# A change to a kernel

A Trainium2 kernel in raw Bass. Each change is traced through the code before it is run; then its result is given, and at the end why.

## The inputs

From the reference program:

~~~python
kernel_name = 'mk_xattn_ffn_d1_seqx_r2_6088c4'
~~~

The reference program's inputs, by name, type and shape:

~~~text
x: float32 [2, 2048, 512]
ctx_1024: float32 [2, 128, 512]
mask_Bx1xSxS2_fk0: float32 [2, 1, 2048, 128]
L0_xattn_wq_w: float32 [512, 512]
L0_xattn_wq_b: float32 [512]
L0_xattn_wk_w: float32 [512, 512]
L0_xattn_wk_b: float32 [512]
L0_xattn_wv_w: float32 [512, 512]
L0_xattn_wv_b: float32 [512]
L0_xattn_wo_w: float32 [512, 512]
L0_xattn_wo_b: float32 [512]
L0_ffn_w_freq_real: float32 [512, 512]
L0_ffn_w_freq_imag: float32 [512, 512]
L0_ffn_bias: float32 [512]
~~~

## The kernel

This version passes the check below. Parts that the changes do not touch are left out, as marked.

~~~python
from contextlib import ExitStack
import concourse.bass as bass
from concourse import mybir
ALU = mybir.AluOpType
ACT = mybir.ActivationFunctionType
AX = mybir.AxisListType
F32 = mybir.dt.float32
F32R = mybir.dt.float32r
F16 = mybir.dt.float16
D = 512
NB = 2
S = 2048
KEYS = 128
CH = 256
NC = NB * S // CH
NS = 4 * NC
V0, V1 = 2, NS + 16
NEG = 1e9
MASK_SCALE = 1e-9 / 32.0 ** 0.5 / 8.0
EPS = 1e-5
NX = 7
NM = 4
NT = 2
NZ = 3
NO = 8
SQ = 8.0
SO = 16.0
def plan():
    fills, slots, held = [], {}, []
    lead = [("CT", 0), ("CT", 1), ("K", 0), ("K", 1), ("ST", 0), ("W1", 0), ("Q", 0, 0), ("Q", 0, 1), ("S", 0),
            ("Q", 0, 2), ("Q", 0, 3), ("S", 1), ("ST", 1), ("Q", 1, 0), ("Q", 1, 1), ("Q", 1, 2), ("S", 2),
            ("Q", 1, 3)]
    front = []
    for f in lead:
        if f[0] == "S":
            front += [("S", f[1], 0), ("S", f[1], 1)]
        else:
# ... lines 38 to 71 left out
def stats_slot(c, t):
    return 4 * (c - 4) + 2 + t
def small_slot(c):
    return 2 if c == 3 else 4 * (c - 3)
def hi_slot(c):
    return 2 if c == 3 else 5 if c == 4 else 4 * (c - 3)
def lo_slot(c):
    return 3 if c == 3 else 4 * (c - 3) + 2
def bo_slot(c):
    return c + 5 if c < 5 else 4 * (c - 3) + 3
def build(nc, x, xt, ctx_in, mask, wq, bq, wk, bk, wv, bv, wo, bo, lparts, tables, bf, eye, sums, pick, out):
    fills, front, slots = plan()
    at = {f: n for n, f in enumerate(fills)}
    with ExitStack() as stack:
        def sem(name):
            return stack.enter_context(nc.semaphore(name))
        base = 16512
        top = nc.sbuf_usable_end
        stack.enter_context(nc.sbuf_tensor("arena", [128, (top - base) // 4 - 16], F32))
        pos = [base]
        def sb(name, shape, dt, where=None):
            n = 2 if dt == F16 else 4
            for s in shape[1:]:
                n *= s
            n = (n + 31) // 32 * 32
            a = pos[0] if where is None else where
            if where is None:
                pos[0] += n
            assert a + n <= top, (name, a + n, top)
            return nc.alloc_sbuf_tensor_at(name, shape, dt, offset=a), a
        xs, _ = sb("xs", [128, NX, 2, D], F32)
        xtr, _ = sb("xtr", [128, NT, 4, CH], F32)
        xth, _ = sb("xth", [128, 2, 4, CH], F16)
        xtl, _ = sb("xtl", [128, 2, 4, CH], F16)
        srow, _ = sb("srow", [128, 2, CH], F16)
        wz, _ = sb("wz", [128, D], F16)
        stok, _ = sb("stok", [128, 2, 2, 128], F32)
        wqh, _ = sb("wqh", [128, 4, D], F16)
        wql, _ = sb("wql", [128, 4, D], F16)
        woh, _ = sb("woh", [128, 4, D], F16)
        wol, _ = sb("wol", [128, 4, D], F16)
        qh, _ = sb("qh", [128, 2, 4, CH], F16)
        ql, _ = sb("ql", [128, 2, 4, CH], F16)
        qs0, a_qs = sb("qs0", [128, 4, 4, CH], F16)
        qs1, _ = sb("qs1", [128, 4, 4, CH], F16)
        qs = [qs0, qs1]
        ks, _ = sb("ks", [128, 4, 4, NB, KEYS], F16)
        vs, _ = sb("vs", [128, NB, D], F32)
        ident, _ = sb("ident", [128, 128], F32)
        ms, _ = sb("ms", [128, NM, 2, KEYS], F32)
        zs, _ = sb("zs", [128, NZ, 2, 4, KEYS], F32)
        pt, a_pt = sb("pt", [128, 2, 4, CH], F32)
        rec, a_rec = sb("rec", [128, 2, CH], F32)
        rzb, _ = sb("rzb", [128, 2, 8, 32], F32)
# ... lines 126 to 129 left out
        x1nh, _ = sb("x1nh", [128, 2, D], F16)
        x1nl, _ = sb("x1nl", [128, 2, D], F16)
        x1h, _ = sb("x1h", [128, 2, 4, 128], F16)
        x1l, _ = sb("x1l", [128, 2, 4, 128], F16)
        mh, _ = sb("mh", [128, 4, D], F16)
        ml, _ = sb("ml", [128, 4, D], F16)
        assert pos[0] == a_x1 + 32768
        tb, _ = sb("tb", [128, 4, D], F32)
        bob, _ = sb("bob", [128, D], F32)
        bfb, _ = sb("bfb", [128, D], F32)
        selh, _ = sb("selh", [128, 128], F16)
        selb, _ = sb("selb", [128, 128], F32)
        bkc, _ = sb("bkc", [128, 4], F32)
        half, _ = sb("half", [128, 2, 2], F32)
        st1, _ = sb("st1", [128, 2, 6], F32)
        ag1, _ = sb("ag1", [128, 2, 2, 2], F32)
        ve1, _ = sb("ve1", [128, 2], F32)
        rs1, _ = sb("rs1", [128, 4, 2], F32)
        h16, _ = sb("h16", [128, 2, 2], F16)
        st2, _ = sb("st2", [128, 2, 6], F32)
        ag2, _ = sb("ag2", [128, 2, 2], F32)
        ve2, _ = sb("ve2", [128, 2], F32)
        rs2, _ = sb("rs2", [128, NO], F32)
        stu, _ = sb("stu", [128, 6], F32)
        agu, _ = sb("agu", [128, 2], F32)
        nmin, _ = sb("nmin", [128, 4, 8], F32)
        nbias, _ = sb("nbias", [128, 4, 8], F32)
        zsum, _ = sb("zsum", [128, 4, 8], F32)
        rz, _ = sb("rz", [128, 4, 8], F32)
        us, a_us = sb("us", [128, 4, D], F32)
        wvs, a_wv = sb("wvs", [128, 4, D], F32)
        wks, _ = sb("wks", [128, 4, D], F32, a_pt)
        cxs, _ = sb("cxs", [128, NB, D], F32, a_ch)
        cxt, _ = sb("cxt", [128, 4, NB, KEYS], F32, a_cl)
        kbd, _ = sb("kbd", [128, 2, 4, 4, KEYS], F16, a_qs)
        bvb, _ = sb("bvb", [128, D], F32, a_cn)
        bqb, _ = sb("bqb", [128, D], F32, a_rec)
        kh, _ = sb("kh", [128, 4, NB, KEYS], F16)
        kl, _ = sb("kl", [128, 4, NB, KEYS], F16)
        lp, _ = sb("lp", [128, 16, 512], F32, a_x1)
        wqs, _ = sb("wqs", [128, 4, D], F32, a_us)
        wos, _ = sb("wos", [128, 4, D], F32, a_wv)
        bank = [stack.enter_context(nc.psum_tensor(f"bank{i}", [128, 512], F32)) for i in range(8)]
        A, PB, CX, G = bank[0:2], bank[2:4], bank[4], bank[5:8]
        d_x = [sem(f"d_x{i}") for i in range(NX)]
        d_m = [sem(f"d_m{i}") for i in range(NM)]
        d_q = [sem(f"d_q{i}") for i in range(2)]
        d_o = [sem(f"d_o{i}") for i in range(NO)]
        d_eye, d_cx, d_wk, d_wv, d_wo, d_bb = (sem(f"d_{n}") for n in ("eye", "cx", "wk", "wv", "wo", "bb"))
        d_wq = [sem(f"d_wq{i}") for i in range(2)]
        d_b, d_bv, d_tb, d_sel = (sem(f"d_{n}") for n in ("b", "bv", "tb", "sel"))
        d_ks, kb_done, p_kz = sem("d_ks"), sem("kb_done"), sem("p_kz")
        d_xt = [sem(f"d_xt{i}") for i in range(NT)]
        d_lp = [sem(f"d_lp{i}") for i in range(4)]
        d_t2 = [sem(f"d_t2{i}") for i in range(2)]
        g_done, sc_done, pt_done, pv_done = (sem(n) for n in ("g_done", "sc_done", "pt_done", "pv_done"))
        g_hi, ex_done, pt_copied, ch_done = (sem(n) for n in ("g_hi", "ex_done", "pt_copied", "ch_done"))
        w_hi, rc_done = sem("w_hi"), sem("rc_done")
        h1_done, h2_done, st_done, wz_hi = (sem(n) for n in ("h1_done", "h2_done", "st_done", "wz_hi"))
        g_free, tt_done, eq_done, mn_done = (sem(n) for n in ("g_free", "tt_done", "eq_done", "mn_done"))
        rz_done, cn_done, s1_done, a1_done, s2_done, a2_done, w_lo = (
            sem(n) for n in ("rz_done", "cn_done", "s1_done", "a1_done", "s2_done", "a2_done", "w_lo"))
        u_done, wz_lo, l0_done = sem("u_done"), sem("wz_lo"), sem("l0_done")
        p_l1, p_l2, p_zero = (sem(n) for n in ("p_l1", "p_l2", "p_zero"))
        p_const, p_ms, p_nb, p_cl, p_st, p_xb, p_r2, p_x1b, p_sm, p_l, p_rz = (
            sem(n) for n in ("p_const", "p_ms", "p_nb", "p_cl", "p_st", "p_xb", "p_r2", "p_x1b", "p_sm", "p_l", "p_rz"))
        hi_count = {}
        for n, f in enumerate(fills):
            if f[0] in ("Q", "M", "K", "W1"):
                hi_count[n] = len(hi_count) + 1
        def tile_of(c, t):
            return 2 * c + t
        x_d = x.rearrange("b (c t p) d -> p (b c) t d", t=2, p=128)
        m_d = mask.rearrange("b o (c t p) k -> p (b o c) t k", t=2, p=128)
        o_d = out.rearrange("b (n p) d -> p (b n) d", p=128)
        def w_view(w):
            return w.rearrange("(k p) n -> p k n", p=128)
        def stack_head(eng, c, j):
            for k, src in enumerate((qh, ql, qh)):
                eng.dma_start(qs[c % 2][32 * k:32 * k + 32, :, j, :],
                              src[32 * j:32 * j + 32, c % 2, :, :]).then_inc(d_q[c % 2], 16)
        def stack_k(eng):
            for k in range(3):
                if k == 2:
                    eng.wait_ge(g_free, at["K", 1] + 1)
                else:
                    eng.wait_ge(g_hi, hi_count[at["K", 1]])
                src = kl if k == 2 else kh
                for j in range(4):
                    eng.dma_start(ks[32 * k:32 * k + 32, :, j, :, :],
                                  src[32 * j:32 * j + 32, :, :, :]).then_inc(d_ks, 16)
        def row(v):
            return v.rearrange("(o n) -> o n", o=1).broadcast_to([128, D])
        block = stack.enter_context(nc.Block())
        @block.sync
        def _(sp):
            def load_x(c):
                if c >= NX:
                    sp.wait_ge(g_free, at["WO", c - NX, 1] + 1)
                sp.dma_start(xs[:, c % NX], x_d[:, c]).then_inc(d_x[c % NX], 16)
            def load_xt(c):
                if c == NT:
                    sp.wait_ge(l0_done, 1)
                elif c > NT:
                    sp.wait_ge(p_l1, c - NT)
                sp.dma_start(xtr[:, c % NT], xt[:, c]).then_inc(d_xt[c % NT], 16)
            def load_mask(c):
                if c >= NM:
                    sp.wait_ge(tt_done, 2 * (4 * (c - NM) + 3) + 2)
                sp.dma_start(ms[:, c % NM], m_d[:, c]).then_inc(d_m[c % NM], 16)
            def stack_q(c):
                sp.wait_ge(g_free, at["Q", c, 3] + 1)
                if c >= 2:
                    sp.wait_ge(sc_done, 2 * (4 * (c - 2) + 3) + 2)
                for j in range(4):
                    stack_head(sp, c, j)
            def turn_x1n(c, t):
                n = tile_of(c, t)
                sp.wait_ge(p_l2, n + 1)
                if c >= 1:
                    sp.wait_ge(g_done, at["FF", c - 1, t] + 1)
                for src, dst in ((x1nh, x1h), (x1nl, x1l)):
                    sp.dma_start_transpose(dst[:, t], src[:, t]).then_inc(d_t2[t], 16)
            def store(c, t):
                n = tile_of(c, t)
                sp.wait_ge(g_free, at["FF", c, t] + 1)
                sp.dma_start(o_d[:, n], x1[:, n % NO, :]).then_inc(d_o[n % NO], 16)
            def load_parts(i):
                sp.dma_start(lp[:, 4 * i:4 * i + 4, :], lparts[:, 4 * i:4 * i + 4, :]).then_inc(d_lp[i], 16)
            sp.dma_start(cxs[:], ctx_in.rearrange("b k d -> k b d")).then_inc(d_cx, 16)
            sp.dma_start(ident[:], eye).then_inc(d_eye, 16)
            load_x(0)
            sp.dma_start(wks[:], w_view(wk)).then_inc(d_wk, 16)
            for i in range(2):
                sp.dma_start(wqs[:, 2 * i:2 * i + 2], w_view(wq)[:, 2 * i:2 * i + 2]).then_inc(d_wq[i], 16)
            load_xt(0)
            load_mask(0)
            load_x(1)
            load_xt(1)
            load_x(2)
            sp.dma_start(wvs[:], w_view(wv)).then_inc(d_wv, 16)
            sp.dma_start(bvb[:], row(bv)).then_inc(d_bv, 16)
            load_mask(1)
            load_parts(0)
            stack_k(sp)
            load_xt(2)
            load_x(3)
            load_parts(1)
            load_parts(2)
            load_parts(3)
            sp.dma_start(tb[:], tables).then_inc(d_tb, 16)
            load_xt(3)
            sp.dma_start(bob[:], row(bo)).then_inc(d_bb, 16)
            sp.dma_start(bfb[:], row(bf)).then_inc(d_bb, 16)
            load_x(4)
            load_mask(2)
            stack_q(1)
            load_xt(4)
            for v in range(V0, V1):
                c, r = divmod(v, 4)
                if v == 3:
                    sp.wait_ge(g_done, at["V", 1] + 1)
                    sp.dma_start(wos[:], w_view(wo)).then_inc(d_wo, 16)
                if v == 5:
                    stack_q(2)
# ... lines 295 to 310 left out
            for i in range(NO):
                sp.wait_ge(d_o[i], 16 * len(range(i, 2 * NC, NO)))
        @block.tensor
        def _(pe):
            def split_mm(o, pairs):
                mm = []
                for (h, l), (m, n) in pairs:
                    mm += [(h, m), (h, n), (l, m)]
                for i, (a, b) in enumerate(mm):
                    last = pe.matmul(o, a, b, start=(i == 0), stop=(i == len(mm) - 1))
                return last
            def full_mm(o, pairs):
                for i, (a, b) in enumerate(pairs):
                    last = pe.matmul(o, a, b, start=(i == 0), stop=(i == len(pairs) - 1))
                return last
            def stat_rows(o, c):
                pe.wait_ge(p_st, c + 1)
                for t in range(2):
                    last = pe.transpose(o[:, 256 + 128 * t:384 + 128 * t], stok[:, c % 2, t], ident[:])
                return last
            def fill(n):
# ... lines 332 to 334 left out
                if n >= 3:
                    pe.wait_ge(g_free, n - 2)
                if kind == "CT":
                    if c == 0:
# ... lines 339 to 342 left out
                elif kind == "K":
                    pe.wait_ge(d_wk, 16)
                    pe.wait_ge(g_free, at["CT", 1] + 1)
                    for i in range(2):
                        g = 128 * (2 * c + i)
                        last = full_mm(o[:, 256 * i:256 * i + 256],
                                       [(wks[:, k, g:g + 128], cxt[:, k]) for k in range(4)])
                elif kind == "W1":
                    pe.wait_ge(d_sel, 3 * 16)
                    pe.wait_ge(w_lo, 2)
                    last = full_mm(o[:], [(selh[:], w[:, k, :]) for w in (wqh, wql) for k in range(4)] + [(selb[:], bqb[:])])
                elif kind == "ST":
                    last = stat_rows(o, c)
                elif kind == "V":
                    pe.wait_ge(d_wv, 16)
                    last = full_mm(o[:], [(cxt[:, k, c, :], wvs[:, k, :]) for k in range(4)])
                elif kind == "U":
                    pe.wait_ge(p_l, 6 if c < 2 else 12)
                    pe.wait_ge(d_tb, 16)
                    u, dt = divmod(c, 2)
                    pairs = []
                    for part in range(2):
                        for k in range(2):
                            lhs = lp[:, 4 * (2 * u + part), 256 * k + 128 * dt:256 * k + 128 * dt + 128]
                            pairs.append((lhs, tb[:, 2 * part + k, :]))
                    last = full_mm(o[:], pairs)
                elif kind == "M":
                    pe.wait_ge(g_free, at["U", 3] + 1)
                    last = full_mm(o[:], [(us[:, k, 128 * c:128 * c + 128], tb[:, k, :]) for k in range(4)])
                elif kind == "Q":
                    pe.wait_ge(w_lo, 2)
                    if c == 0:
                        pe.wait_ge(l0_done, 1)
                    else:
                        pe.wait_ge(p_l1, c)
# ... lines 378 to 382 left out
                    for i, (a, b) in enumerate(mm):
                        pe.matmul(o[:, 0:256], a, b, start=(i == 0), stop=False)
                    pe.wait_ge(wz_lo, 1)
                    pe.wait_ge(st_done, c + 1)
                    last = pe.matmul(o[:, 0:256], wz[:, g], srow[:, c % 2], start=False, stop=True)
# ... lines 388 to 391 left out
                    pe.wait_ge(ch_done, 4 * c + 4)
                    pe.wait_ge(p_cl, 4 * c + 4)
                    g = slice(128 * f, 128 * f + 128)
                    last = split_mm(o[:], [((ch[:, c % 2, k, g], cl[:, c % 2, k, g]), (woh[:, k, :], wol[:, k, :]))
                                           for k in range(4)])
                elif kind == "FF":
                    pe.wait_ge(g_free, at["M", 3] + 1)
                    pe.wait_ge(d_t2[f], 32 * (c + 1))
                    last = split_mm(o[:], [((x1h[:, f, k, :], x1l[:, f, k, :]), (mh[:, k, :], ml[:, k, :]))
                                           for k in range(4)])
                last.then_inc(g_done, 1)
            def scores(s, t):
                n = 2 * s + t
                c, g = divmod(s, 4)
                if n >= 2:
                    pe.wait_ge(tt_done, n - 1)
                if c == 0:
                    pe.wait_ge(kb_done, 8)
                    pe.wait_ge(g_free, at["Q", 0, g] + 1)
                    tok = slice(128 * t, 128 * t + 128)
                    for j in range(4):
                        last = full_mm(A[n % 2][:, 128 * j:128 * j + 128],
                                       [(qh[:, 0, g, tok], kbd[:, 0, g, j, :]), (ql[:, 0, g, tok], kbd[:, 0, g, j, :]),
                                        (qh[:, 0, g, tok], kbd[:, 1, g, j, :])])
                    last.then_inc(sc_done, 1)
                    return
                if s == 4:
                    pe.wait_ge(d_ks, 12 * 16)
                if g == 0:
                    pe.wait_ge(d_q[c % 2], 12 * 16 * ((c + 1) // 2))
# ... lines 422 to 462 left out
        def _(act):
            def stat_copy(src, c):
                if c == 0:
                    act.wait_ge(p_zero, 2)
                return act.copy(srow[0:64, c % 2], src[0:64, 256:512])
            def hi(n):
                kind, c, *rest = fills[n]
                if kind == "ST":
                    act.wait_ge(g_done, n + 1)
                    stat_copy(G[n % 3], c).then_inc(st_done, 1)
                if n not in hi_count:
                    return
                f = rest[0] if rest else 0
                src = G[n % 3]
                act.wait_ge(g_done, n + 1)
                if kind == "M":
                    last = act.activation(mh[:, c, :], src[:], ACT.Identity, scale=SO)
                elif kind == "K":
                    if c == 0:
                        act.wait_ge(d_b, 16)
                    for i in range(2):
                        g = 2 * c + i
                        last = act.activation(kh[:, g].rearrange("p b k -> p (b k)"), src[:, 256 * i:256 * i + 256],
                                              ACT.Identity, bias=bkc[:, g:g + 1])
                elif kind == "W1":
                    last = act.copy(wz[:], src[:])
                elif kind == "Q":
                    if f == 2 and 3 <= c + 1 < NC:
                        stat_copy(src, c + 1).then_inc(st_done, 1)
                    if f == 0 and c == 2:
                        act.wait_ge(sc_done, 8)
                    if f == 0 and c >= 3:
                        act.wait_ge(d_q[c % 2], 12 * 16 * ((c - 1) // 2))
                    last = act.copy(qh[:, c % 2, f, :], src[:, 0:256])
                last.then_inc(g_hi, 1)
            def split_hi(c):
                act.wait_ge(d_xt[c % NT], 16 * (c // NT + 1))
                if c >= 2:
                    act.wait_ge(g_done, at["Q", c - 2, 3] + 1)
                act.copy(xth[:, c % 2], xtr[:, c % NT]).then_inc(h1_done, 1)
            def norm_hi2(c, t):
                n = tile_of(c, t)
                act.wait_ge(g_free, at["WO", c, t] + 1)
                if c >= 1:
                    act.wait_ge(d_t2[t], 32 * c)
                act.copy(x1nh[:, t], x1[:, n % NO, :]).then_inc(h2_done, 1)
            def exps(s, t):
                if t == 0:
                    act.wait_ge(p_nb, s + 1)
                for j in range(4):
                    z = zs[:, s % NZ, t, j, :]
                    i = 4 * t + j
                    last = act.activation(z, z, ACT.Exp, bias=nbias[:, s % 4, i:i + 1], scale=-NEG,
                                          accum_out=zsum[:, s % 4, i:i + 1])
                if t == 1:
                    last.then_inc(ex_done, 1)
# ... lines 519 to 523 left out
            def copy_rec(s):
                act.wait_ge(pv_done, s + 1)
                act.copy(rec[:, s % 2, :], CX[:, 256:512]).then_inc(rc_done, 1)
            def ctx_hi(s):
                c, g = divmod(s, 4)
                act.wait_ge(cn_done, s + 1)
                if g == 0 and c >= 2:
                    act.wait_ge(g_done, at["WO", c - 2, 1] + 1)
                act.copy(ch[:, c % 2, g, :], cn[:, s % 2, :]).then_inc(ch_done, 1)
            act.dma_start(bkc[:], bk).then_inc(d_b, 16)
            act.dma_start(selh[:], sums).then_inc(d_sel, 16)
            act.dma_start(selb[:], pick).then_inc(d_sel, 16)
            act.dma_start(bqb[:], row(bq)).then_inc(d_sel, 16)
            for i in range(2):
                k = slice(2 * i, 2 * i + 2)
                act.wait_ge(d_wq[i], 16)
                act.activation(wqh[:, k], wqs[:, k], ACT.Identity, scale=SQ).then_inc(w_hi, 1)
            hi(at["K", 0])
            hi(at["K", 1])
            split_hi(0)
            hi(at["ST", 0])
            hi(at["W1", 0])
            split_hi(1)
            for f in range(4):
                hi(at["Q", 0, f])
            exps(0, 0)
            hi(at["ST", 1])
            hi(at["Q", 1, 0])
            exps(0, 1)
            hi(at["Q", 1, 1])
            split_hi(2)
            hi(at["Q", 1, 2])
            hi(at["Q", 1, 3])
            for v in range(V0, V1):
                c, r = divmod(v, 4)
                held, mids = slots[v][1:]
                if v == 5:
                    act.wait_ge(d_wo, 16)
                    act.activation(woh[:], wos[:], ACT.Identity, scale=SO).then_inc(w_hi, 1)
                if 0 <= v - 4 < NS:
                    copy_rec(v - 4)
# ... lines 565 to 567 left out
                    copy_pt(v - 2, 0)
                    copy_pt(v - 2, 1)
                if 0 <= v - 1 < NS:
                    exps(v - 1, 1)
                if 0 <= v - 4 < NS:
                    ctx_hi(v - 4)
                for n in held + mids:
                    hi(n)
                if r == 1 and 0 <= c - 2 < NC:
                    norm_hi2(c - 2, 0)
                if r == 2 and 0 <= c - 2 < NC:
                    norm_hi2(c - 2, 1)
                for a in range(3, NC):
# ... lines 581 to 583 left out
        def _(dve):
            def lo(n):
                kind, c, *rest = fills[n]
                f = rest[0] if rest else 0
                src = G[n % 3]
                if n in hi_count:
                    dve.wait_ge(g_hi, hi_count[n])
                elif kind == "ST":
                    dve.wait_ge(st_done, c + 1)
                else:
                    dve.wait_ge(g_done, n + 1)
                if kind == "CT":
                    last = dve.tensor_copy(cxt[:, :, c], src[:].rearrange("p (k n) -> p k n", k=4))
                elif kind == "V":
                    dve.wait_ge(d_bv, 16)
                    last = dve.tensor_tensor(vs[:, c, :], src[:], bvb[:], ALU.add)
                elif kind == "U":
                    dve.bn_stats(stu[:], src[:]).then_inc(u_done, 1)
                    dve.wait_ge(u_done, 2 * c + 1)
                    dve.bn_aggr(agu[:], stu[:]).then_inc(u_done, 1)
                    dve.wait_ge(u_done, 2 * c + 2)
                    last = dve.tensor_scalar(us[:, c, :], src[:], agu[:, 0:1], 1.0 / D, ALU.subtract, ALU.mult)
                elif kind == "M":
                    last = dve.scalar_tensor_tensor(out=ml[:, c, :], in0=src[:], scalar=SO, in1=mh[:, c, :],
                                                    op0=ALU.mult, op1=ALU.subtract)
                elif kind == "K":
                    for i in range(2):
                        g = 2 * c + i
                        last = dve.scalar_tensor_tensor(
                            out=kl[:, g].rearrange("p b k -> p (b k)"), in0=src[:, 256 * i:256 * i + 256],
                            scalar=bkc[:, g:g + 1], in1=kh[:, g].rearrange("p b k -> p (b k)"),
                            op0=ALU.add, op1=ALU.subtract)
                elif kind == "W1":
                    last = dve.tensor_tensor(wz[32:64], src[32:64], wz[32:64], ALU.subtract)
                    last.then_inc(wz_lo, 1)
                    dve.wait_ge(wz_lo, 1)
                    dve.engine_nop().then_inc(g_free, 1)
                    return
                elif kind == "ST":
                    dve.engine_nop().then_inc(g_free, 1)
                    return
                elif kind == "Q":
                    last = dve.tensor_tensor(ql[:, c % 2, f, :], src[:, 0:256], qh[:, c % 2, f, :], ALU.subtract)
                elif kind == "WO":
                    n1 = tile_of(c, f)
                    dve.wait_ge(p_xb, n1 + 1)
                    if n1 >= NO:
                        dve.wait_ge(d_o[n1 % NO], 16 * (n1 // NO))
                    last = dve.scalar_tensor_tensor(out=x1[:, n1 % NO, :], in0=src[:], scalar=1.0 / SO,
                                                    in1=xs[:, c % NX, f, :], op0=ALU.mult, op1=ALU.add)
                elif kind == "FF":
                    n1 = tile_of(c, f)
                    dve.wait_ge(p_x1b, n1 + 1)
                    last = dve.scalar_tensor_tensor(out=x1[:, n1 % NO, :], in0=src[:], scalar=rs2[:, n1 % NO:n1 % NO + 1],
                                                    in1=x1[:, n1 % NO, :], op0=ALU.mult, op1=ALU.add)
                last.then_inc(g_free, 1)
            def mask_mul(s, t):
                n = 2 * s + t
                c = s // 4
                dve.wait_ge(sc_done, n + 1)
                dve.wait_ge(p_ms, c + 1)
                if t == 0 and s >= NZ:
                    dve.wait_ge(pt_done, 2 * (s - NZ) + 2)
                dve.tensor_tensor(zs[:, s % NZ, t], A[n % 2][:].rearrange("p (h k) -> p h k", h=4),
                                  ms[:, c % NM, t, :].unsqueeze(1).broadcast_to([128, 4, KEYS]),
                                  ALU.mult).then_inc(tt_done, 1)
            def zero_to_neg(s):
                z = zs[:, s % NZ].rearrange("p t h k -> p (t h k)")
                dve.wait_ge(tt_done, 2 * s + 2)
                dve.scalar_tensor_tensor(out=z, in0=z, scalar=0.0, in1=z, op0=ALU.is_equal,
                                         op1=ALU.subtract).then_inc(eq_done, 1)
            def least(s):
                dve.wait_ge(eq_done, s + 1)
                dve.tensor_reduce(nmin[:, s % 4, :], zs[:, s % NZ].rearrange("p t h k -> p (t h) k"),
                                  AX.X, ALU.min).then_inc(mn_done, 1)
# ... lines 659 to 661 left out
            def ctx_norm(s):
                dve.wait_ge(rc_done, s + 1)
                if s >= 2:
                    dve.wait_ge(p_cl, s - 1)
                dve.tensor_tensor(cn[:, s % 2, :], CX[:, 0:256], rec[:, s % 2, :], ALU.mult).then_inc(cn_done, 1)
            def split_lo0():
                dve.wait_ge(h1_done, 1)
                dve.tensor_tensor(xtl[:, 0], xtr[:, 0], xth[:, 0], ALU.subtract).then_inc(l0_done, 1)
            def stats1(c, t):
                n = tile_of(c, t)
# ... lines 672 to 675 left out
                if n >= 2:
                    dve.wait_ge(a1_done, n - 1)
                dve.bn_stats(st1[:, t, :], xs[:, c % NX, t, :]).then_inc(s1_done, 1)
            def mean1(c, t):
                n = tile_of(c, t)
                dve.wait_ge(s1_done, n + 1)
                dve.bn_aggr(ag1[:, c % 2, t, :], st1[:, t, :]).then_inc(a1_done, 1)
            def moments(c):
                for stats in (stats1, mean1):
                    for t in range(2):
                        stats(c, t)
            def spread_k():
                dve.wait_ge(p_kz, 1)
                dve.wait_ge(g_free, at["K", 1] + 1)
                for i, src in enumerate((kh, kl)):
                    for j in range(4):
                        q = slice(32 * j, 32 * j + 32)
                        dve.tensor_copy(kbd[q, i, :, j, :], src[q, :, 0, :]).then_inc(kb_done, 1)
            def stats2(c, t):
                n = tile_of(c, t)
                dve.wait_ge(g_free, at["WO", c, t] + 1)
                if n >= 2:
                    dve.wait_ge(p_r2, n - 1)
                dve.bn_stats(st2[:, t, :], x1[:, n % NO, :]).then_inc(s2_done, 1)
            def mean2(c, t):
                n = tile_of(c, t)
# ... lines 702 to 705 left out
            moments(0)
            for i in range(2):
                k = slice(2 * i, 2 * i + 2)
                dve.wait_ge(w_hi, i + 1)
                dve.scalar_tensor_tensor(out=wql[:, k], in0=wqs[:, k], scalar=SQ, in1=wqh[:, k],
                                         op0=ALU.mult, op1=ALU.subtract).then_inc(w_lo, 1)
            lo(at["K", 0])
            lo(at["K", 1])
            split_lo0()
            lo(at["ST", 0])
            spread_k()
            lo(at["W1", 0])
            moments(1)
            lo(at["Q", 0, 0])
            lo(at["Q", 0, 1])
            mask_mul(0, 0)
            mask_mul(0, 1)
            zero_to_neg(0)
            least(0)
            lo(at["Q", 0, 2])
            lo(at["Q", 0, 3])
            moments(2)
            mask_mul(1, 0)
            mask_mul(1, 1)
            zero_to_neg(1)
            lo(at["ST", 1])
            least(1)
            for f in range(4):
                lo(at["Q", 1, f])
            moments(3)
            for v in range(V0, V1):
                c, r = divmod(v, 4)
                held, mids = slots[v][1:]
                if 0 <= v < NS:
                    mask_mul(v, 0)
                    mask_mul(v, 1)
                if 0 <= v < NS:
                    zero_to_neg(v)
                if 0 <= v - 4 < NS:
                    ctx_norm(v - 4)
                if 0 <= v < NS:
                    least(v)
                for n in held + mids:
                    lo(n)
                tasks = []
                tasks += [(stats1, mean1, a, t) for a in range(4, NC) for t in range(2) if stats_slot(a, t) == v]
                if r == 0 and 0 <= c - 2 < NC:
                    tasks.append((stats2, mean2, c - 2, 0))
                if r == 1 and 0 <= c - 2 < NC:
# ... lines 755 to 761 left out
                if v in (6, 7):
                    k = slice(2 * (v - 6), 2 * (v - 6) + 2)
                    dve.wait_ge(w_hi, 3)
                    dve.scalar_tensor_tensor(out=wol[:, k], in0=wos[:, k], scalar=SO, in1=woh[:, k],
                                             op0=ALU.mult, op1=ALU.subtract).then_inc(w_lo, 1)
        @block.gpsimd
        def _(pool):
# ... lines 769 to 773 left out
            def stat_cols(c):
                pool.wait_ge(a1_done, 2 * c + 2)
                a = ag1[:, c % 2]
                step(pool.tensor_scalar(ve1[:], a[:, :, 1], EPS, None, ALU.add))
                if c >= 4:
                    pool.wait_ge(p_ms, c - 3)
                pool.tensor_tensor(rs1[:, c % 4], ve1[:], half[:, 0], ALU.pow)
                step(pool.tensor_tensor(a[:, :, 1], ve1[:], half[:, 1], ALU.pow))
                step(pool.tensor_copy(h16[:], a))
                if c >= 2:
                    pool.wait_ge(st_done, c - 1)
                z = stok[:, c % 2, :, 0:64].rearrange("p t (u w) -> p t u w", u=2)[:, :, :, 0:2]
                step(pool.tensor_copy(z, h16[:].unsqueeze(2).broadcast_to([128, 2, 2, 2])))
                pool.tensor_tensor(stok[:, c % 2, :, 2:4], a, h16[:], ALU.subtract).then_inc(p_st, 1)
            def split_lo(c):
                pool.wait_ge(h1_done, c + 1)
                pool.tensor_tensor(xtl[:, c % 2], xtr[:, c % NT], xth[:, c % 2], ALU.subtract).then_inc(p_l1, 1)
# ... lines 791 to 814 left out
            def scale_mask(c):
                pool.wait_ge(d_m[c % NM], 16 * (c // NM + 1))
                pool.wait_ge(p_st, c + 1)
                for t in range(2):
                    z = ms[:, c % NM, t]
                    last = pool.tensor_scalar(z, z, rs1[:, c % 4, t:t + 1], MASK_SCALE, ALU.mult, ALU.mult)
                last.then_inc(p_ms, 1)
            def bias(s):
                pool.wait_ge(mn_done, s + 1)
                if s >= 4:
                    pool.wait_ge(ex_done, s - 3)
                pool.tensor_scalar(nbias[:, s % 4, :], nmin[:, s % 4, :], NEG, None, ALU.mult).then_inc(p_nb, 1)
# ... lines 827 to 831 left out
            def ctx_lo(s):
                c, g = divmod(s, 4)
                pool.wait_ge(ch_done, s + 1)
                pool.tensor_tensor(cl[:, c % 2, g, :], cn[:, s % 2, :], ch[:, c % 2, g, :],
                                   ALU.subtract).then_inc(p_cl, 1)
            def fold(q):
                o1, o2 = ((ALU.add, ALU.add), (ALU.subtract, ALU.add),
                          (ALU.add, ALU.subtract), (ALU.subtract, ALU.subtract))[q]
                pool.wait_ge(d_lp[q], 16)
                for i, (a, b, o) in enumerate(((0, 1, o1), (2, 3, o1), (0, 2, o2))):
                    if i == 2:
                        pool.wait_ge(p_l, 3 * q + 2)
                    a, b = 4 * q + a, 4 * q + b
                    pool.tensor_tensor(lp[:, a, :], lp[:, a, :], lp[:, b, :], o).then_inc(p_l, 1)
            pool.memset(half[:, 0], -0.5).then_inc(p_const, 1)
            pool.memset(half[:, 1], 0.5).then_inc(p_const, 1)
            pool.memset(stok[:], 0.0).then_inc(p_zero, 1)
            pool.memset(srow[:], 0.0).then_inc(p_zero, 1)
            pool.memset(kbd[:], 0.0).then_inc(p_kz, 1)
            pool.wait_ge(p_const, 2)
            pool.wait_ge(p_zero, 2)
            stat_cols(0)
            scale_mask(0)
            stat_cols(1)
            split_lo(1)
            bias(0)
            stat_cols(2)
            split_lo(2)
            bias(1)
            scale_mask(1)
            fold(0)
            for v in range(V0, V1):
                c, r = divmod(v, 4)
                if 0 <= v - 3 < NS:
                    spread(v - 3)
                for a in range(3, NC):
# ... lines 868 to 888 left out
                    scale_mask(c + 1)
                for a in range(3, NC):
                    if lo_slot(a) == v:
                        split_lo(a)
                for q in {2: [1], 3: [2], 4: [3]}.get(v, []):
                    fold(q)
def host_layout(wr, wi):
    import numpy as np
    n = D // 2
    k = np.arange(n)
    p, q = k, (D - k) % D
    z = np.zeros((n, n), wr.dtype)
    def four(m):
        return [m[np.ix_(p, p)].copy(), m[np.ix_(q, p)].copy(), m[np.ix_(p, q)].copy(), m[np.ix_(q, q)].copy()]
    l1 = four(wr)
    a, b, c, d = four(wi)
    a[0], b[0], c[0], d[0] = wr[n, p], z[0], wr[n, q], z[0]
    l2 = [a, b, c, d]
    c, d, a, b = four(wi)
    a[:, 0], b[:, 0], c[:, 0], d[:, 0] = wr[p, n], wr[q, n], z[0], z[0]
    l3 = [a, b, c, d]
    a, b, c, d = four(wr)
    a[0], b[0], c[0], d[0] = wi[n, q], wi[n, p], z[0], z[0]
    a[:, 0], b[:, 0], c[:, 0], d[:, 0] = wi[p, n], wi[q, n], z[0], z[0]
    a[0, 0], b[0, 0] = wr[n, n], z[0, 0]
    l4 = [a, b, c, d]
    parts = np.stack([m.reshape(2, 128, n).transpose(1, 0, 2).reshape(128, 2 * n) for m in l1 + l2 + l3 + l4], 1)
    return np.ascontiguousarray(parts)
# ... lines 917 to 919 left out
    sums[:, [0, 2, 32]] = -1.0
    pick[0, [1, 3, 33]] = SQ
    return sums, pick
def dft_tables():
    import numpy as np
    n = D // 2
    kj = np.outer(np.arange(n), np.arange(D)) % D
    c, s = np.cos(2 * np.pi * kj / D), np.sin(2 * np.pi * kj / D)
    c[0] = 0.5
    s[0] = 1.0 - 2.0 * (np.arange(D) % 2)
    t = np.concatenate([c, s]).astype(np.float32).reshape(4, 128, D).transpose(1, 0, 2)
    return np.ascontiguousarray(t)
def kernel(x, ctx_1024, mask_Bx1xSxS2_fk0, L0_xattn_wq_w, L0_xattn_wq_b, L0_xattn_wk_w, L0_xattn_wk_b,
           L0_xattn_wv_w, L0_xattn_wv_b, L0_xattn_wo_w, L0_xattn_wo_b, L0_ffn_w_freq_real,
           L0_ffn_w_freq_imag, L0_ffn_bias):
    import numpy as np
    import concourse.bacc as bacc
# ... lines 937 to 948 left out
    args = [nc.dram_tensor(n, a.shape, mybir.dt.from_np(a.dtype), kind="ExternalInput").ap()
            for n, a in arrays.items()]
    args.append(nc.dram_tensor("out_0", (NB, S, D), F32, kind="ExternalOutput").ap())
# ... lines 952 to 955 left out
~~~

## The check

Each version is built for the chip and then run in the instruction-level simulator with its race detector on. The run must end, and the outputs must be finite and agree with the reference within bounds. A version can fail by a data race, a semaphore race, a deadlock, NaN or inf, wrong values, a read of memory that it has not written, or a refusal by the build. The simulator fills memory that was never written with NaN and refuses most reads of bytes that still belong to an earlier tile. The race detector takes semaphore waits and drains, with what follows from them, as order. Queue order serves between TensorE's matmuls and transposes, except in the row-tile case below; on another engine it does not order a compute instruction's write after an earlier compute instruction's read, whatever the distance. It also counts as data races, when nothing orders them, two engines on one PSUM bank and 32-partition quadrant, reads included; two matmuls from different row tiles of one tiling mode into one bank and quadrant; and two Pool instructions in which different Q7 cores both read or both write the same 16 partitions, the cores being counted from each operand's start partition. A wait on an engine's compute instruction covers its earlier compute instructions. Most reads of SBUF or PSUM bytes last written under another tensor's name are refused, padding included.

## Change 1, to the kernel above

~~~diff
--- before.py
+++ after.py
@@ -27,8 +27,8 @@
 SO = 16.0
 def plan():
     fills, slots, held = [], {}, []
-    lead = [("CT", 0), ("CT", 1), ("K", 0), ("K", 1), ("ST", 0), ("W1", 0), ("Q", 0, 0), ("Q", 0, 1), ("S", 0),
-            ("Q", 0, 2), ("Q", 0, 3), ("S", 1), ("ST", 1), ("Q", 1, 0), ("Q", 1, 1), ("Q", 1, 2), ("S", 2),
+    lead = [("CT", 0), ("CT", 1), ("K", 0), ("ST", 0), ("W1", 0), ("Q", 0, 0), ("Q", 0, 1), ("S", 0),
+            ("Q", 0, 2), ("S", 1), ("K", 1), ("Q", 0, 3), ("ST", 1), ("Q", 1, 0), ("S", 2), ("Q", 1, 1), ("Q", 1, 2),
             ("Q", 1, 3)]
     front = []
     for f in lead:
@@ -134,7 +134,9 @@
         mh, _ = sb("mh", [128, 4, D], F16)
         ml, _ = sb("ml", [128, 4, D], F16)
         assert pos[0] == a_x1 + 32768
-        tb, _ = sb("tb", [128, 4, D], F32)
+        tb, _ = sb("tb", [128, 4, D // 2], F32)
+        od, _ = sb("od", [128, 2, D // 2], F32)
+        mf, _ = sb("mf", [128, D], F32)
         bob, _ = sb("bob", [128, D], F32)
         bfb, _ = sb("bfb", [128, D], F32)
         selh, _ = sb("selh", [128, 128], F16)
@@ -178,7 +180,7 @@
         d_eye, d_cx, d_wk, d_wv, d_wo, d_bb = (sem(f"d_{n}") for n in ("eye", "cx", "wk", "wv", "wo", "bb"))
         d_wq = [sem(f"d_wq{i}") for i in range(2)]
         d_b, d_bv, d_tb, d_sel = (sem(f"d_{n}") for n in ("b", "bv", "tb", "sel"))
-        d_ks, kb_done, p_kz = sem("d_ks"), sem("kb_done"), sem("p_kz")
+        d_ks, kb_hi, kb_lo, p_kz = sem("d_ks"), sem("kb_hi"), sem("kb_lo"), sem("p_kz")
         d_xt = [sem(f"d_xt{i}") for i in range(NT)]
         d_lp = [sem(f"d_lp{i}") for i in range(4)]
         d_t2 = [sem(f"d_t2{i}") for i in range(2)]
@@ -189,13 +191,13 @@
         g_free, tt_done, eq_done, mn_done = (sem(n) for n in ("g_free", "tt_done", "eq_done", "mn_done"))
         rz_done, cn_done, s1_done, a1_done, s2_done, a2_done, w_lo = (
             sem(n) for n in ("rz_done", "cn_done", "s1_done", "a1_done", "s2_done", "a2_done", "w_lo"))
-        u_done, wz_lo, l0_done = sem("u_done"), sem("wz_lo"), sem("l0_done")
+        u_done, wz_lo, l0_done, m_hi, m_lo = (sem(n) for n in ("u_done", "wz_lo", "l0_done", "m_hi", "m_lo"))
         p_l1, p_l2, p_zero = (sem(n) for n in ("p_l1", "p_l2", "p_zero"))
         p_const, p_ms, p_nb, p_cl, p_st, p_xb, p_r2, p_x1b, p_sm, p_l, p_rz = (
             sem(n) for n in ("p_const", "p_ms", "p_nb", "p_cl", "p_st", "p_xb", "p_r2", "p_x1b", "p_sm", "p_l", "p_rz"))
         hi_count = {}
         for n, f in enumerate(fills):
-            if f[0] in ("Q", "M", "K", "W1"):
+            if f[0] in ("Q", "U", "M", "K", "W1"):
                 hi_count[n] = len(hi_count) + 1
         def tile_of(c, t):
             return 2 * c + t
@@ -258,8 +260,8 @@
                 sp.dma_start(lp[:, 4 * i:4 * i + 4, :], lparts[:, 4 * i:4 * i + 4, :]).then_inc(d_lp[i], 16)
             sp.dma_start(cxs[:], ctx_in.rearrange("b k d -> k b d")).then_inc(d_cx, 16)
             sp.dma_start(ident[:], eye).then_inc(d_eye, 16)
+            sp.dma_start(wks[:], w_view(wk)).then_inc(d_wk, 16)
             load_x(0)
-            sp.dma_start(wks[:], w_view(wk)).then_inc(d_wk, 16)
             for i in range(2):
                 sp.dma_start(wqs[:, 2 * i:2 * i + 2], w_view(wq)[:, 2 * i:2 * i + 2]).then_inc(d_wq[i], 16)
             load_xt(0)
@@ -271,10 +273,10 @@
             sp.dma_start(bvb[:], row(bv)).then_inc(d_bv, 16)
             load_mask(1)
             load_parts(0)
-            stack_k(sp)
             load_xt(2)
             load_x(3)
             load_parts(1)
+            stack_k(sp)
             load_parts(2)
             load_parts(3)
             sp.dma_start(tb[:], tables).then_inc(d_tb, 16)
@@ -319,9 +321,9 @@
                 for i, (a, b) in enumerate(mm):
                     last = pe.matmul(o, a, b, start=(i == 0), stop=(i == len(mm) - 1))
                 return last
-            def full_mm(o, pairs):
+            def full_mm(o, pairs, first=True):
                 for i, (a, b) in enumerate(pairs):
-                    last = pe.matmul(o, a, b, start=(i == 0), stop=(i == len(pairs) - 1))
+                    last = pe.matmul(o, a, b, start=(first and i == 0), stop=(i == len(pairs) - 1))
                 return last
             def stat_rows(o, c):
                 pe.wait_ge(p_st, c + 1)
@@ -349,8 +351,9 @@
                                        [(wks[:, k, g:g + 128], cxt[:, k]) for k in range(4)])
                 elif kind == "W1":
                     pe.wait_ge(d_sel, 3 * 16)
+                    pe.matmul(o[:], selb[:], bqb[:], start=True, stop=False)
                     pe.wait_ge(w_lo, 2)
-                    last = full_mm(o[:], [(selh[:], w[:, k, :]) for w in (wqh, wql) for k in range(4)] + [(selb[:], bqb[:])])
+                    last = full_mm(o[:], [(selh[:], w[:, k, :]) for w in (wqh, wql) for k in range(4)], False)
                 elif kind == "ST":
                     last = stat_rows(o, c)
                 elif kind == "V":
@@ -360,15 +363,17 @@
                     pe.wait_ge(p_l, 6 if c < 2 else 12)
                     pe.wait_ge(d_tb, 16)
                     u, dt = divmod(c, 2)
-                    pairs = []
-                    for part in range(2):
-                        for k in range(2):
+                    for k in range(2):
+                        pairs = []
+                        for part in range(2):
                             lhs = lp[:, 4 * (2 * u + part), 256 * k + 128 * dt:256 * k + 128 * dt + 128]
                             pairs.append((lhs, tb[:, 2 * part + k, :]))
-                    last = full_mm(o[:], pairs)
+                        last = full_mm(o[:, 256 * k:256 * k + 256], pairs)
                 elif kind == "M":
                     pe.wait_ge(g_free, at["U", 3] + 1)
-                    last = full_mm(o[:], [(us[:, k, 128 * c:128 * c + 128], tb[:, k, :]) for k in range(4)])
+                    for k in range(2):
+                        last = full_mm(o[:, 256 * k:256 * k + 256],
+                                       [(us[:, p, 128 * c:128 * c + 128], tb[:, p, :]) for p in (k, 2 + k)])
                 elif kind == "Q":
                     pe.wait_ge(w_lo, 2)
                     if c == 0:
@@ -395,7 +400,7 @@
                     last = split_mm(o[:], [((ch[:, c % 2, k, g], cl[:, c % 2, k, g]), (woh[:, k, :], wol[:, k, :]))
                                            for k in range(4)])
                 elif kind == "FF":
-                    pe.wait_ge(g_free, at["M", 3] + 1)
+                    pe.wait_ge(m_lo, 4)
                     pe.wait_ge(d_t2[f], 32 * (c + 1))
                     last = split_mm(o[:], [((x1h[:, f, k, :], x1l[:, f, k, :]), (mh[:, k, :], ml[:, k, :]))
                                            for k in range(4)])
@@ -406,7 +411,8 @@
                 if n >= 2:
                     pe.wait_ge(tt_done, n - 1)
                 if c == 0:
-                    pe.wait_ge(kb_done, 8)
+                    pe.wait_ge(kb_hi, 4 * (g // 2 + 1))
+                    pe.wait_ge(kb_lo, 4 * (g // 2 + 1))
                     pe.wait_ge(g_free, at["Q", 0, g] + 1)
                     tok = slice(128 * t, 128 * t + 128)
                     for j in range(4):
@@ -475,8 +481,10 @@
                 f = rest[0] if rest else 0
                 src = G[n % 3]
                 act.wait_ge(g_done, n + 1)
-                if kind == "M":
-                    last = act.activation(mh[:, c, :], src[:], ACT.Identity, scale=SO)
+                if kind in ("U", "M"):
+                    if c >= 2 or kind == "M":
+                        act.wait_ge(g_free, (at[kind, c - 2] if c >= 2 else at["U", c + 2]) + 1)
+                    last = act.copy(od[:, c % 2], src[:, 256:512])
                 elif kind == "K":
                     if c == 0:
                         act.wait_ge(d_b, 16)
@@ -495,6 +503,15 @@
                         act.wait_ge(d_q[c % 2], 12 * 16 * ((c - 1) // 2))
                     last = act.copy(qh[:, c % 2, f, :], src[:, 0:256])
                 last.then_inc(g_hi, 1)
+            def spread_k(h):
+                act.wait_ge(p_kz, 1)
+                act.wait_ge(g_hi, hi_count[at["K", h]])
+                for j in range(4):
+                    q = slice(32 * j, 32 * j + 32)
+                    act.copy(kbd[q, 0, 2 * h:2 * h + 2, j, :], kh[q, 2 * h:2 * h + 2, 0, :]).then_inc(kb_hi, 1)
+            def high_m(c):
+                act.wait_ge(g_free, at["M", c] + 1)
+                act.activation(mh[:, c, :], mf[:], ACT.Identity, scale=SO / D).then_inc(m_hi, 1)
             def split_hi(c):
                 act.wait_ge(d_xt[c % NT], 16 * (c // NT + 1))
                 if c >= 2:
@@ -539,19 +556,23 @@
                 act.wait_ge(d_wq[i], 16)
                 act.activation(wqh[:, k], wqs[:, k], ACT.Identity, scale=SQ).then_inc(w_hi, 1)
             hi(at["K", 0])
-            hi(at["K", 1])
             split_hi(0)
+            spread_k(0)
             hi(at["ST", 0])
             hi(at["W1", 0])
+            hi(at["Q", 0, 0])
+            hi(at["Q", 0, 1])
             split_hi(1)
-            for f in range(4):
-                hi(at["Q", 0, f])
+            hi(at["Q", 0, 2])
             exps(0, 0)
+            hi(at["K", 1])
+            spread_k(1)
+            hi(at["Q", 0, 3])
+            exps(0, 1)
             hi(at["ST", 1])
             hi(at["Q", 1, 0])
-            exps(0, 1)
+            split_hi(2)
             hi(at["Q", 1, 1])
-            split_hi(2)
             hi(at["Q", 1, 2])
             hi(at["Q", 1, 3])
             for v in range(V0, V1):
@@ -571,6 +592,8 @@
                     exps(v - 1, 1)
                 if 0 <= v - 4 < NS:
                     ctx_hi(v - 4)
+                if 0 <= v - 9 < 4:
+                    high_m(v - 9)
                 for n in held + mids:
                     hi(n)
                 if r == 1 and 0 <= c - 2 < NC:
@@ -598,14 +621,18 @@
                     dve.wait_ge(d_bv, 16)
                     last = dve.tensor_tensor(vs[:, c, :], src[:], bvb[:], ALU.add)
                 elif kind == "U":
-                    dve.bn_stats(stu[:], src[:]).then_inc(u_done, 1)
+                    dve.bn_stats(stu[:], src[:, 0:256]).then_inc(u_done, 1)
                     dve.wait_ge(u_done, 2 * c + 1)
                     dve.bn_aggr(agu[:], stu[:]).then_inc(u_done, 1)
                     dve.wait_ge(u_done, 2 * c + 2)
-                    last = dve.tensor_scalar(us[:, c, :], src[:], agu[:, 0:1], 1.0 / D, ALU.subtract, ALU.mult)
+                    for i, o in enumerate((ALU.add, ALU.subtract)):
+                        last = dve.scalar_tensor_tensor(out=us[:, c, 256 * i:256 * i + 256], in0=src[:, 0:256],
+                                                        scalar=agu[:, 0:1], in1=od[:, c % 2], op0=ALU.subtract, op1=o)
                 elif kind == "M":
-                    last = dve.scalar_tensor_tensor(out=ml[:, c, :], in0=src[:], scalar=SO, in1=mh[:, c, :],
-                                                    op0=ALU.mult, op1=ALU.subtract)
+                    if c >= 1:
+                        dve.wait_ge(m_lo, c)
+                    for i, o in enumerate((ALU.add, ALU.subtract)):
+                        last = dve.tensor_tensor(mf[:, 256 * i:256 * i + 256], src[:, 0:256], od[:, c % 2], o)
                 elif kind == "K":
                     for i in range(2):
                         g = 2 * c + i
@@ -637,6 +664,10 @@
                     last = dve.scalar_tensor_tensor(out=x1[:, n1 % NO, :], in0=src[:], scalar=rs2[:, n1 % NO:n1 % NO + 1],
                                                     in1=x1[:, n1 % NO, :], op0=ALU.mult, op1=ALU.add)
                 last.then_inc(g_free, 1)
+            def low_m(c):
+                dve.wait_ge(m_hi, c + 1)
+                dve.scalar_tensor_tensor(out=ml[:, c, :], in0=mf[:], scalar=SO / D, in1=mh[:, c, :],
+                                         op0=ALU.mult, op1=ALU.subtract).then_inc(m_lo, 1)
             def mask_mul(s, t):
                 n = 2 * s + t
                 c = s // 4
@@ -684,13 +715,12 @@
                 for stats in (stats1, mean1):
                     for t in range(2):
                         stats(c, t)
-            def spread_k():
+            def spread_k(h):
                 dve.wait_ge(p_kz, 1)
-                dve.wait_ge(g_free, at["K", 1] + 1)
-                for i, src in enumerate((kh, kl)):
-                    for j in range(4):
-                        q = slice(32 * j, 32 * j + 32)
-                        dve.tensor_copy(kbd[q, i, :, j, :], src[q, :, 0, :]).then_inc(kb_done, 1)
+                dve.wait_ge(g_free, at["K", h] + 1)
+                for j in range(4):
+                    q = slice(32 * j, 32 * j + 32)
+                    dve.tensor_copy(kbd[q, 1, 2 * h:2 * h + 2, j, :], kl[q, 2 * h:2 * h + 2, 0, :]).then_inc(kb_lo, 1)
             def stats2(c, t):
                 n = tile_of(c, t)
                 dve.wait_ge(g_free, at["WO", c, t] + 1)
@@ -709,13 +739,11 @@
                 dve.wait_ge(w_hi, i + 1)
                 dve.scalar_tensor_tensor(out=wql[:, k], in0=wqs[:, k], scalar=SQ, in1=wqh[:, k],
                                          op0=ALU.mult, op1=ALU.subtract).then_inc(w_lo, 1)
+            split_lo0()
             lo(at["K", 0])
-            lo(at["K", 1])
-            split_lo0()
+            spread_k(0)
             lo(at["ST", 0])
-            spread_k()
             lo(at["W1", 0])
-            moments(1)
             lo(at["Q", 0, 0])
             lo(at["Q", 0, 1])
             mask_mul(0, 0)
@@ -723,16 +751,21 @@
             zero_to_neg(0)
             least(0)
             lo(at["Q", 0, 2])
-            lo(at["Q", 0, 3])
-            moments(2)
+            moments(1)
             mask_mul(1, 0)
             mask_mul(1, 1)
             zero_to_neg(1)
+            lo(at["K", 1])
+            spread_k(1)
+            least(1)
+            lo(at["Q", 0, 3])
             lo(at["ST", 1])
-            least(1)
-            for f in range(4):
-                lo(at["Q", 1, f])
+            moments(2)
+            lo(at["Q", 1, 0])
             moments(3)
+            lo(at["Q", 1, 1])
+            lo(at["Q", 1, 2])
+            lo(at["Q", 1, 3])
             for v in range(V0, V1):
                 c, r = divmod(v, 4)
                 held, mids = slots[v][1:]
@@ -745,6 +778,8 @@
                     ctx_norm(v - 4)
                 if 0 <= v < NS:
                     least(v)
+                if 0 <= v - 9 < 4:
+                    low_m(v - 9)
                 for n in held + mids:
                     lo(n)
                 tasks = []
@@ -850,15 +885,16 @@
             pool.memset(kbd[:], 0.0).then_inc(p_kz, 1)
             pool.wait_ge(p_const, 2)
             pool.wait_ge(p_zero, 2)
+            pool.wait_ge(p_kz, 1)
             stat_cols(0)
             scale_mask(0)
+            bias(0)
             stat_cols(1)
             split_lo(1)
-            bias(0)
+            bias(1)
+            scale_mask(1)
             stat_cols(2)
             split_lo(2)
-            bias(1)
-            scale_mask(1)
             fold(0)
             for v in range(V0, V1):
                 c, r = divmod(v, 4)
@@ -892,10 +928,13 @@
                         split_lo(a)
                 for q in {2: [1], 3: [2], 4: [3]}.get(v, []):
                     fold(q)
+def frequencies():
+    import numpy as np
+    return np.concatenate([np.arange(0, D // 2, 2), np.arange(1, D // 2, 2)])
 def host_layout(wr, wi):
     import numpy as np
     n = D // 2
-    k = np.arange(n)
+    k = frequencies()
     p, q = k, (D - k) % D
     z = np.zeros((n, n), wr.dtype)
     def four(m):
@@ -923,11 +962,11 @@
 def dft_tables():
     import numpy as np
     n = D // 2
-    kj = np.outer(np.arange(n), np.arange(D)) % D
+    kj = np.outer(frequencies(), np.arange(n)) % D
     c, s = np.cos(2 * np.pi * kj / D), np.sin(2 * np.pi * kj / D)
     c[0] = 0.5
-    s[0] = 1.0 - 2.0 * (np.arange(D) % 2)
-    t = np.concatenate([c, s]).astype(np.float32).reshape(4, 128, D).transpose(1, 0, 2)
+    s[0] = 1.0 - 2.0 * (np.arange(n) % 2)
+    t = np.concatenate([c, s]).astype(np.float32).reshape(4, 128, n).transpose(1, 0, 2)
     return np.ascontiguousarray(t)
 def kernel(x, ctx_1024, mask_Bx1xSxS2_fk0, L0_xattn_wq_w, L0_xattn_wq_b, L0_xattn_wk_w, L0_xattn_wk_b,
            L0_xattn_wv_w, L0_xattn_wv_b, L0_xattn_wo_w, L0_xattn_wo_b, L0_ffn_w_freq_real,
~~~

### Trace

1. Hunks in order.
- `lead`: K1 moves between S1 and Q(0,3); S2 moves after Q(1,0).
- `tb` halves; `od`, `mf` are new.
- `kb_done` splits into `kb_hi`/`kb_lo`; `m_hi`, `m_lo` are new; U joins `hi_count`.
- SP: `wks` before `load_x(0)`; `stack_k` after `load_parts(1)`.
- `full_mm` gains `first`; W1 starts with the bias product; U and M form two 256-column groups.
- FF waits `m_lo`; scores wait `kb_hi`, `kb_lo`.
- ACT: U/M copy to `od`, plus `spread_k`, `high_m`, new lead order.
- DVE: U/M combine halves, plus `low_m`, `spread_k(h)`, new lead order.
- Pool: added `p_kz` wait, biases earlier.
- Host: even frequencies, then odd ones.

2. Space. Old `tb` is 4·512·4 = 8192 B. New: `tb` 4096, `od` 2048, `mf` 2048, total 8192. The arena is unchanged, and the assertion `pos[0] == a_x1 + 32768` precedes these lines.

3. Do the counters still match their indices? Fills run CT0 0, CT1 1, K0 2, ST0 3, W1 4, Q00 5, Q01 6, Q02 7, K1 8, Q03 9, ST1 10, Q10 11 to Q13 14. `hi_count`: K0 1, W1 2, Q00 3, Q01 4, Q02 5, K1 6, Q03 7. The ACT calls follow exactly that order. The DVE calls are K0, ST0, W1, Q00, Q01, Q02, K1, Q03, ST1, Q10..Q13, also matching; the CT calls lie in omitted lines. Both counts agree.

4. Can the lead deadlock? PE runs ... Q01, S0, Q02, S1, K1, Q03, ST1, Q10, S2, Q11, unless hidden plan lines rearrange it.
- S0 needs `kb_hi` 4 and `kb_lo` 4, supplied by ACT and DVE `spread_k(0)` after K0 and `p_kz`.
- S1 t0 needs `tt_done` 1 from `mask_mul(0,0)`, which needs S0 and `p_ms` 1. Pool supplies `p_ms` before `bias(0)`.
- K1 (n=8) needs `g_free` 6; Q00 supplies it. ACT reaches `hi(K1)` after `exps(0,0)`, which needs `p_nb` 1, hence `least(0)`; that needs S0 and `p_ms` 1.
- ST1 needs `p_st` 2. Pool has `stat_cols(1)` after `bias(0)` and needs `a1_done` 4 from `moments(1)`, placed before `lo(K1)`.
- `bias(1)` needs `least(1)`, before `lo(ST1)` on DVE.
- S2 needs both spreads at 8 and `tt_done` 3, then 4: `mask_mul(1,*)` and `spread_k(1)` are already behind.
No cycle among printed waits.

5. SP: `load_xt(2)` and `load_x(3)` now precede `stack_k`, which blocks for `g_hi` 6 and `g_free` 9. K1 depends on no later load. `split_hi(2)` and `moments(3)` get their data. Later, `load_xt(3)` waits for `p_l1` 1, from `split_lo(1)`. This drains.

6. Is `kbd` complete when read? Spread h writes groups 2h and 2h+1: `kbd[q, 0, 2 * h:2 * h + 2, j, :]` on ACT, index 1 on DVE. Scores g waits 4·(g//2+1) on both. Shapes are [32,2,128] each side, starts 0/32/64/96. ACT reads `kh` behind its own `g_hi`; DVE reads `kl` behind `g_free`. `kbd` aliases `qs0`, whose next write waits `sc_done` 8. Closed by those waits.

7. Aliases stretched by late K1: `wks` lies under `pt`, yet ACT passes `hi(K1)`, with its `g_done` wait, before any `copy_pt`. `cxt` lies under `cl`, and V reads it later still than K1. Nothing is overwritten early.

8. W1: start=True on `selb`/`bqb` behind `d_sel` 48, then eight start=False products over the same bank and columns. The Trainium skill's PSUM page says the first clears the bits and later ones accumulate; one group is open. `bqb` is read before `rec` is written.

9. U and M groups: columns 0:256 close before columns 256:512 start. Clearing the bank's bits leaves data intact, and the first half receives no further add. Values survive.

10. Bank sharing: ACT reads `src[:, 256:512]`, DVE reads `src[:, 0:256]` in one bank. `lo` begins with `dve.wait_ge(g_hi, hi_count[n])` since U is now counted. PE reuse waits `g_free`. Ordered.

11. `od` reuse: U2 waits U0's `g_free`, U3 U1's, M0 U2's, M1 U3's, M2 M0's, M3 M1's. All readers end in that `g_free`. `agu`: the next `bn_aggr` waits for its `bn_stats`, which covers the earlier `us` operations. `us` over `wqs`: DVE's U writes stand behind `g_hi`, which follows PE and the earlier DVE work.

12. `mf`: `lo(M c)` waits `m_lo` c, `high_m` waits `g_free` of M c, `low_m` waits `m_hi`. No data gap. `mh`/`ml` lie over `lp` parts 12..15; PE's M waits `g_free` of U3, so those reads ended.

13. Does `m_lo` allow progress? `low_m(0)` is at v=9 before that slot's `lo`s. So `lo(M0)` must be in v≤8, `lo(M1)` in 9, `lo(M2)` in 10, `lo(M3)` in 11. M placement is in omitted plan lines. The printed ends fit: `ctx_hi(3)` is at v=7, stats2 of chunk 0 at v=8 and 9, `norm_hi2` at 9 and 10. `V1 = NS + 16` leaves FF of the last chunk in slots 72 to 79, so FF(0) falls around 12 to 15, after M in 8..11. `low_m(3)` runs at v=12, after `mask_mul(12)`; PE must not place FF(0,0) before scores 12. No printed line decides that; it stays open, with no fault shown.

14. Arithmetic. For even f the table repeats at n+256, for odd f it changes sign, so outputs are E+O and E−O. `tb` chunks 0..3 are cos even, cos odd, sin even, sin odd. U uses `2 * part + k`, M uses p in (k, 2+k): k=0 even, k=1 odd. The Nyquist row `s[0]` sits in an even chunk and repeats. The mean over 512 is mean(E), which `bn_stats(src[:, 0:256])` gives. 1/D moves from `us` to `SO / D` in both `mh` and `ml`. `host_layout` indexes by the same list, frequency 0 still first, so its row-0 fixes hold. Both output partition chunks become even/odd by `dt`, as M expects.

15. Pool hazards: `scale_mask(0)` waits `p_st` 1 before `stat_cols(1)` rewrites `ve1`, `h16`. For `stat_cols(2)`, `scale_mask(1)` waits `p_st` 2. `rs1` has four slots. `moments(2)` rewriting `ag1[:, 0]` relies on partly hidden `stats1` waits; in any case `lo(ST1)`, behind `st_done` 2 and thus `p_st` 2, precedes it. `moments(3)` rewriting `ag1[:, 1]` has the same cover.

16. Weighing: no printed fault in data order, counts, values or space. The riskiest new access is `mf`, rewritten per M and closed by `dve.wait_ge(m_lo, c)`; its residual risk is a slot mismatch in the hidden plan, which would be a deadlock. The forecast is a pass.

Verdict before the run: it passes the check (chance of passing: 80 in 100).

### Result

The version passed the check. It also gave the right result on a Trainium2 chip.

## Why change 1 passed

A near version failed with a data race:

~~~text
RaceCondition: Serialization hazard (Pool instruction with Q7 core 2 reading SBUF partitions 32-47 then Pool instruction with Q7 core 0 reading SBUF partitions 32-47): the earlier instruction is Pool instruction #18 and engine Pool is only synchronized with Pool instructions through #16 when the current instruction issues; two Q7 cores both reading, or both writing, the same 16 SBUF partitions at the same time can corrupt data and hang the Pool engine (seen on trn2 hardware). Make the Pool engine wait for the earlier instruction's completion before it issues the current one.
Earlier instruction:
[cut]
~~~

From that version to this one (the hunks that bear on the fault; one other is left out):

~~~diff
--- before.py
+++ after.py
@@ -412,5 +412,6 @@
                     pe.wait_ge(tt_done, n - 1)
                 if c == 0:
-                    pe.wait_ge(kb_done, 8 * (g // 2 + 1))
+                    pe.wait_ge(kb_hi, 4 * (g // 2 + 1))
+                    pe.wait_ge(kb_lo, 4 * (g // 2 + 1))
                     pe.wait_ge(g_free, at["Q", 0, g] + 1)
                     tok = slice(128 * t, 128 * t + 128)
@@ -503,4 +504,10 @@
                     last = act.copy(qh[:, c % 2, f, :], src[:, 0:256])
                 last.then_inc(g_hi, 1)
+            def spread_k(h):
+                act.wait_ge(p_kz, 1)
+                act.wait_ge(g_hi, hi_count[at["K", h]])
+                for j in range(4):
+                    q = slice(32 * j, 32 * j + 32)
+                    act.copy(kbd[q, 0, 2 * h:2 * h + 2, j, :], kh[q, 2 * h:2 * h + 2, 0, :]).then_inc(kb_hi, 1)
             def high_m(c):
                 act.wait_ge(g_free, at["M", c] + 1)
@@ -551,4 +558,5 @@
             hi(at["K", 0])
             split_hi(0)
+            spread_k(0)
             hi(at["ST", 0])
             hi(at["W1", 0])
@@ -559,4 +567,5 @@
             exps(0, 0)
             hi(at["K", 1])
+            spread_k(1)
             hi(at["Q", 0, 3])
             exps(0, 1)
@@ -707,4 +716,10 @@
                     for t in range(2):
                         stats(c, t)
+            def spread_k(h):
+                dve.wait_ge(p_kz, 1)
+                dve.wait_ge(g_free, at["K", h] + 1)
+                for j in range(4):
+                    q = slice(32 * j, 32 * j + 32)
+                    dve.tensor_copy(kbd[q, 1, 2 * h:2 * h + 2, j, :], kl[q, 2 * h:2 * h + 2, 0, :]).then_inc(kb_lo, 1)
             def stats2(c, t):
                 n = tile_of(c, t)
@@ -727,4 +742,5 @@
             split_lo0()
             lo(at["K", 0])
+            spread_k(0)
             lo(at["ST", 0])
             lo(at["W1", 0])
@@ -741,4 +757,5 @@
             zero_to_neg(1)
             lo(at["K", 1])
+            spread_k(1)
             least(1)
             lo(at["Q", 0, 3])
@@ -862,14 +879,4 @@
                     a, b = 4 * q + a, 4 * q + b
                     pool.tensor_tensor(lp[:, a, :], lp[:, a, :], lp[:, b, :], o).then_inc(p_l, 1)
-            def spread_k(h):
-                for i, src in enumerate((kh, kl)):
-                    if i == 0:
-                        pool.wait_ge(g_hi, hi_count[at["K", h]])
-                    else:
-                        pool.wait_ge(g_free, at["K", h] + 1)
-                    for j in range(4):
-                        q = slice(32 * j, 32 * j + 32)
-                        pool.tensor_copy(kbd[q, i, 2 * h:2 * h + 2, j, :],
-                                         src[q, 2 * h:2 * h + 2, 0, :]).then_inc(kb_done, 1)
             pool.memset(half[:, 0], -0.5).then_inc(p_const, 1)
             pool.memset(half[:, 1], 0.5).then_inc(p_const, 1)
@@ -882,10 +889,8 @@
             stat_cols(0)
             scale_mask(0)
-            spread_k(0)
             bias(0)
             stat_cols(1)
             split_lo(1)
             bias(1)
-            spread_k(1)
             scale_mask(1)
             stat_cols(2)
~~~

The easiest break was moving the K spreading to another engine. `spread_k` copies quadrants: `q = slice(32 * j, 32 * j + 32)`, with operands starting at partitions 0, 32, 64 and 96.

The near version ran those copies on Pool, straight after `scale_mask(0)` and again after `bias(1)`. By the settled rule, the Q7 cores of a Pool compute instruction are counted from the operand's start partition. A full-width operand from partition 0 gives partitions 32-47 to core 2. The copy with j=1 starts at 32 and gives them to core 0. The message names exactly those two readers. The pair is likely a `scale_mask` `tensor_scalar` and the j=1 copy. The first near copies waited on `g_hi`, which ACT raised in `hi(at["K", 0])` before it had waited for anything from Pool, directly or through PE or DVE, so nothing there waited for Pool #18; the message says order reached only #16.

Here `act.copy(kbd[q, 0, ...` and `dve.tensor_copy(kbd[q, 1, ...` do the work. Those engines have no Q7 cores, and the printed Pool instructions near the spot all start at partition 0. The split keeps its data order: each engine waits for `p_kz` and for its K half, and PE waits for both `kb_hi` and `kb_lo` at `4 * (g // 2 + 1)`.

The trace in hindsight. The forecast was right. Step 6 carried it: each spread half waits for its source and both counters gate the scores. The gap is in steps 6 and 15: neither looks at start partitions against Q7 cores, the hazard that felled the near version, nor notes that Pool does none of the 32-partition copies. Step 13 rested on the left-out `plan` lines for where M and FF fall; the pass settles that the slots fit. Step 3 left the CT calls unseen and step 15 part of `stats1`; the pass settles both for this version.

To carry over. When partition-sliced copies are placed on Pool or moved to it, compare their start partitions with neighbouring full-width Pool instructions: a different start assigns the same 16 partitions to another Q7 core and, where both read or both write them, Pool needs a wait from which the earlier instruction's completion follows, directly or through other engines' waits, or an explicit drain.
